# A change to a kernel

A Trainium2 kernel in raw Bass. Each change is traced through the code before it is run; then its result is given, and at the end why.

## The inputs

From the reference program:

~~~python
kernel_name = 'mk_recurrent_d1_jaxref_r4_6bab86'
~~~

The reference program's inputs, by name, type and shape:

~~~text
L0_attn_x: float32 [2, 2048, 256]
L0_attn_in_proj_w: float32 [1024, 256]
L0_attn_conv_w: float32 [512, 4]
L0_attn_conv_b: float32 [512]
L0_attn_x_proj_w: float32 [48, 512]
L0_attn_dt_proj_w: float32 [512, 16]
L0_attn_dt_proj_b: float32 [512]
L0_attn_A_log: float32 [512, 16]
L0_attn_D: float32 [512]
L0_attn_out_proj_w: float32 [256, 512]
L0_attn_mlp_w1: float32 [1024, 256]
L0_attn_mlp_w2: float32 [256, 1024]
L0_ffn_gate_w: float32 [256, 8]
L0_ffn_gate_b: float32 [8]
L0_ffn_w1: float32 [8, 256, 1024]
L0_ffn_b1: float32 [8, 1024]
L0_ffn_w2: float32 [8, 1024, 256]
L0_ffn_b2: float32 [8, 256]
~~~

## The kernel

This version passes the check below. Parts that the changes do not touch are left out, as marked.

~~~python
from contextlib import ExitStack
import concourse.bass as bass
from concourse import mybir
F32 = mybir.dt.float32
I32 = mybir.dt.int32
ALU = mybir.AluOpType
ACT = mybir.ActivationFunctionType
AX_X = mybir.AxisListType.X
P = 128
BATCH, SEQ, DM = 2, 2048, 256
DI = 2 * DM
NS = 16
RK = 16
XD = RK + 2 * NS
TAPS = 4
NE, HID = 8, 1024
BT = 512
NB = BATCH * SEQ // BT
NT = BT // P
AT = NB * NT
KC = DM // P
DC = DI // P
HC = HID // P
SLOTS = 256
TILES = (2 * BATCH * SEQ + NE * (SLOTS - 1)) // SLOTS
ZTILES = TILES + 1
LN_EPS = 1e-5
RMS_EPS = 1.1920929e-07
P_CONVW = 0
P_CONVB = P_CONVW + DC * TAPS
P_DTB = P_CONVB + DC
P_D = P_DTB + DC
P_ALOG = P_D + DC
P_GATE = P_ALOG + NS * DC
P_XPROJ = P_GATE + KC * NE
P_END = P_XPROJ + DC * XD
W1_COLS = KC * HID + HC
A_USES = ["TR0", "TR1", "IN0", "IN1", "IN2", "IN3", "XD", "CT", "DT0", "DT1", "DT2", "DT3"]
C_USES = (["YT%d" % c for c in range(DC)] + ["Z%d" % c for c in range(DC)] + ["OUT0", "OUT1", "T10", "T11"]
          + [w % q for q in range(2) for w in ("M1%d0", "M1%d1", "M1%d2", "M1%d3", "M2%d0", "M2%d1")])
M_USES = ["UP0", "UP1", "UP2", "UP3", "MT", "DN0", "DN1"]
PRE_AC = NB * KC
PRE_M = 4
PER_BODY = 6
FIRST_BODY = 1
assert PER_BODY * (NB - 1 - FIRST_BODY) < TILES <= PER_BODY * (NB - FIRST_BODY)
assert PRE_AC % 2 == 0 and len(A_USES) % 2 == 0 and len(C_USES) % 2 == 0 and PER_BODY * len(M_USES) % 2 == 0
A_WORK = (["LOADX", "XR", "TR0", "TR1", "HALO", "IN0", "IN1", "IN2", "CV0", "IN3", "SL0", "CV1", "SL1", "CV2",
           "SL2", "CV3", "SL3", "HKEEP", "XD", "BOUT", "CT", "DT0", "DT1", "DT2", "DT3", "SP", "DT", "DTU"])
C_WORK = (["LOADN"] + ["YT%d" % c for c in range(DC)] + ["Z%d" % c for c in range(DC)]
          + ["OUT0", "OUT1", "RMS", "NORM", "T10", "T11"]
          + [w % q for q in range(2) for w in ("M1%d0", "M1%d1", "M1%d2", "M1%d3", "M2%d0", "M2%d1")] + ["STORE"])
M_WORK = ["UP0", "UP1", "UP2", "UP3", "MT", "DN0", "DN1", "NEXT"]
def spread(work, first, last):
    slots = {}
    for i, w in enumerate(work):
        slots.setdefault(first + i * (last - first) // len(work), []).append(w)
    return slots
def schedule(with_c, with_a, tiles):
    n = NS * DC
    c = spread(C_WORK, 5, 42) if with_c else {}
    a = spread(A_WORK, 38, n - 1) if with_a else {}
    m = spread([(w, t) for t in range(tiles) for w in M_WORK], 0, n)
    order = []
    for s in range(NS):
        for k in range(DC):
            i = s * DC + k
            order.append(("S", "SCAN", (s, k)))
            order.append(("Y", "ADD", (s - 1, k)))
            order += [("M", w, t) for w, t in m.get(i, [])]
            order += [("C", w, None) for w in c.get(i, [])]
            order += [("A", w, None) for w in a.get(i, [])]
        order.append(("S", "KEEP", (s, None)))
    return order
def mamba_moe(nc, x, params, weights, w_dt, moe1, moe2, moe_b2, gate_b, mlp, out, b_rows, xn_rows, s_rows,
              slot_x, slot_y):
    with ExitStack() as ctx:
        def sb(name, shape, dtype=F32):
            return ctx.enter_context(nc.sbuf_tensor(name, shape, dtype))
        def sem(name):
            return ctx.enter_context(nc.semaphore(name))
        par = sb("par", [P, P_END])
        wts = sb("wts", [P, KC * 2 * DI + DC * DM])
        w_in = wts[:, 0:KC * 2 * DI].rearrange("p (k n) -> p k n", k=KC)
        w_out = wts[:, KC * 2 * DI:].rearrange("p (k n) -> p k n", k=DC)
        wdt = sb("wdt", [RK, DI])
        wm = sb("wm", [P, KC * HID + HC * DM])
        wm1 = wm[:, 0:KC * HID].rearrange("p (k n) -> p k n", k=KC)
        wm2 = wm[:, KC * HID:].rearrange("p (k n) -> p k n", k=HC)
        ident = sb("ident", [P, P])
        ones = sb("ones", [P, P])
        below = sb("below", [P, P])
        w1 = sb("w1", [P, W1_COLS])
        w1v = w1[:, 0:KC * HID].rearrange("p (k n) -> p k n", k=KC)
        w2 = sb("w2", [P, HC, DM])
        b2row = sb("b2row", [1, DM])
        xs = sb("xs", [P, 2, 2, DM])
        xsT = sb("xsT", [P, KC, SLOTS])
        ys = sb("ys", [P, 2, 2, DM])
        late = sb("late", [P, AT * DM])
        xn_all = late[:, :].rearrange("p (t d) -> p t d", t=AT)
        acc = late[:, 0:2 * NT * DI].rearrange("p (b t d) -> p b t d", b=2, t=NT)
        hid = late[:, 2 * NT * DI:2 * NT * DI + 2 * HC * SLOTS].rearrange("p (b k t) -> p b k t", b=2, k=HC)
        xa = sb("xa", [P, NT, DM])
        x1 = sb("x1", [P, NT, DM])
        xrT = sb("xrT", [P, 2, KC, BT])
        xpad = sb("xpad", [P, DC, TAPS - 1 + BT])
        x1T = xpad[:, 0:KC, 0:BT]
        xc = sb("xc", [P, 2, DC, BT])
        dt = sb("dt", [P, 2, DC, BT])
        dtu = sb("dtu", [P, 2, DC, BT])
        xdT = sb("xdT", [XD, BT])
        xdt = sb("xdt", [P, 2, NT, XD])
        th = sb("th", [P, 2, BT])
        halo = sb("halo", [P, 2, DC, TAPS - 1])
        carry = sb("carry", [P, 2, NS * DC])
        h = sb("h", [P, 2, DC, BT])
        bb = sb("bb", [P, 2, BT])
# ... lines 119 to 136 left out
        AE = AT * NE
# ... lines 138 to 141 left out
        EARLY, GATEB, RED, CNT, COUNTS, NTILE, ENDS, BASE, STEPS, TI, EF = 0, 64, 72, 104, 112, 240, 248, 256, 264, 280, 328
# ... lines 143 to 156 left out
        decay = ctx.enter_context(nc.psum_tensor("decay", [P, 2, BT], F32))
        hT = ctx.enter_context(nc.psum_tensor("hT", [P, 2, DI], F32))
        ac = ctx.enter_context(nc.psum_tensor("ac", [P, 2, 512], F32))
        mo = ctx.enter_context(nc.psum_tensor("mo", [P, 2, 512], F32))
# ... lines 161 to 194 left out
        dbu_ready = sem("dbu_ready")
        scanned = sem("scanned")
        carried = sem("carried")
        hT_ready = sem("hT_ready")
        y_added = sem("y_added")
        x1_in = sem("x1_in")
# ... lines 201 to 206 left out
        m_tanh = sem("m_tanh")
        s_out = sem("s_out")
        w1_in = sem("w1_in")
        w2_in = sem("w2_in")
        xs_in = [sem("xs_in0"), sem("xs_in1")]
        ys_out = [sem("ys_out0"), sem("ys_out1")]
        gathered = [sem("gathered0"), sem("gathered1")]
        sx_in = [sem("sx_in0"), sem("sx_in1")]
        d_scaled = sem("d_scaled")
        d_mixed = sem("d_mixed")
        d_gate = sem("d_gate")
        d_prod = sem("d_prod")
        d_ready = sem("d_ready")
        stored = [sem("stored0"), sem("stored1")]
        x_t = x.rearrange("(b h t p) d -> h b p t d", b=BATCH, t=NT, p=P)
        out_t = out.rearrange("(b h t p) d -> h b p t d", b=BATCH, t=NT, p=P)
        xn_t = xn_rows.rearrange("(m p t) d -> m p (t d)", p=P, t=NT)
        s_t = s_rows.rearrange("(m p t) d -> m p (t d)", p=P, t=NT)
        slot_x_t = slot_x.rearrange("(i p r) d -> i p (r d)", p=P, r=2)
        slot_y_t = slot_y.rearrange("(i p r) d -> i p (r d)", p=P, r=2)
        def flat3(ap):
            return ap.rearrange("p t d -> p (t d)")
        def before_a(m):
            if isinstance(m, int) and m == 0:
                return PRE_AC // 2
            return m * ((len(A_USES) + len(C_USES)) // 2) + (PRE_AC - len(C_USES)) // 2
        def before_c(m):
            last = isinstance(m, int) and m == NB - 1
            a_uses = NB * len(A_USES) // 2 if last else (m + 2) * (len(A_USES) // 2)
            return a_uses + m * (len(C_USES) // 2) + PRE_AC // 2
        def before_m(n):
            return (n - FIRST_BODY) * (PER_BODY * len(M_USES) // 2) + PRE_M // 2
        def full(eng, sems, before, u):
            eng.wait_ge(sems[u % 2], before + (u // 2 + 1))
        def free(eng, sems, before, u):
            eng.wait_ge(sems[u % 2], before + (u // 2 + 1))
        def read_out(eng, sems, before, u):
            eng.wait_ge(sems[u % 2], before + (u // 2 + 2))
        def apart(eng):
            eng.sem_inc(aside, 1)
        def walk(eng, do):
            def body(n, p, with_c, with_a, tiles):
                for kind, name, i in schedule(with_c, with_a, tiles):
                    if kind == "S":
                        do(kind, name, i, n, p)
                    elif kind == "Y" and i[0] >= 0:
                        do(kind, name, i, n, p)
                    elif kind == "Y" and with_c:
                        do(kind, name, (NS - 1, i[1]), n - 1, 1 - p)
                    elif kind == "C":
                        do(kind, name, i, n - 1, 1 - p)
                    elif kind == "A":
                        do(kind, name, i, n + 1, 1 - p)
                    elif kind == "M":
                        do(kind, name, i, n, p)
            for name in A_WORK:
                do("A", name, None, 0, 0)
            body(0, 0, False, True, 0)
            do("M", "START", None, 0, 0)
            with eng.Fori(0, (NB - 2) // 2) as i:
                body(i * 2 + 1, 1, True, True, PER_BODY)
                body(i * 2 + 2, 0, True, True, PER_BODY)
            body(NB - 1, 1, True, False, TILES - PER_BODY * (NB - 1 - FIRST_BODY))
            for k in range(DC):
                do("Y", "ADD", (NS - 1, k), NB - 1, 1)
            for name in C_WORK:
                do("C", name, None, NB - 1, 1)
        CONSTS = 14
        STATS = 2 * NB + 5
        AE = AT * NE
        neg_a = par[:, P_ALOG:P_ALOG + NS * DC]
        def x_dst(g):
            return xn_all[:, g * NT:(g + 1) * NT, :]
        def is_last_tile(m, i):
            return int(isinstance(m, int) and (m - FIRST_BODY) * PER_BODY + i == TILES - 1)
        def store(sp, g):
            sp.wait_ge(d_ready, g + 1)
            sp.dma_start(out_t[g // 2, g % 2], sx[:, g % 2, 0]).then_inc(stored[g % 2], 16)
        def finish(dve, g):
            b = g % 2
            dve.wait_ge(d_gate, g + 1)
            dve.wait_ge(sx_in[b], 32 * (g // 2 + 1))
            nc.vector.tensor_tensor(sx[:, b, 0], sx[:, b, 0], gy[:, b, 0], ALU.mult).then_inc(d_prod, 1)
            dve.wait_ge(d_prod, g + 1)
            nc.vector.tensor_tensor(sx[:, b, 0], sx[:, b, 0], sx[:, b, 1], ALU.add).then_inc(d_ready, 1)
        block = ctx.enter_context(nc.Block())
        @block.sync
        def _(sp):
# ... lines 295 to 311 left out
            def load_first(i):
                apart(sp)
                e = sp.value_load(eid[0:1, bass.ds(i, 1)], min_val=0, max_val=NE - 1)
                sp.dma_start(w1[:, :], moe1[bass.ds(e, 1)].rearrange("a p n -> p (a n)")).then_inc(w1_in, 16)
            def load_second(i):
                apart(sp)
                e = sp.value_load(eid[0:1, bass.ds(i, 1)], min_val=0, max_val=NE - 1)
                sp.dma_start(w2[:, :, :].rearrange("p k n -> p (k n)"),
                             moe2[bass.ds(e, 1)].rearrange("a p n -> p (a n)")).then_inc(w2_in, 16)
                sp.dma_start(b2row[:, :], moe_b2[bass.ds(e, 1)]).then_inc(w2_in, 16)
            def load_rows(i, slot):
                sp.dma_start(xs[:, slot, :, :].rearrange("p r d -> p (r d)"),
                             slot_x_t[bass.ds(i, 1)].rearrange("a p n -> p (a n)")).then_inc(xs_in[slot], 16)
            def load_b(m, s):
                sp.dma_start(bb[:, s % 2, :], b_rows[bass.ds(m * NS + s, 1), :].rearrange("a t -> (a t)")
                             .partition_broadcast(P)).then_inc(bb_in[s % 2], 16)
            def do(kind, name, i, m, p):
                if kind == "S" and name == "SCAN" and i[1] == 0:
                    s = i[0]
                    if s == 0:
                        sp.wait_ge(b_out, m * 16 + 16)
                        apart(sp)
                        if not (isinstance(m, int) and m == 0):
                            sp.wait_ge(dbu_ready, m * (NS * DC))
                        else:
                            sp.wait_ge(routed, 2)
                        load_b(m, 0)
                        load_b(m, 1)
                    elif s < NS - 1:
                        sp.wait_ge(dbu_ready, m * (NS * DC) + s * DC)
                        load_b(m, s + 1)
                elif kind == "A" and name == "LOADX":
                    if isinstance(m, int) and m == 1:
                        full(sp, ac_full, before_a(0), A_USES.index("TR1"))
                    elif not isinstance(m, int):
                        full(sp, ac_full, before_c(m - 2), C_USES.index("T11"))
                    sp.dma_start(flat3(xa[:, :, :]), xn_t[bass.ds(m, 1)].rearrange("a p n -> p (a n)")).then_inc(xa_in, 16)
                elif kind == "C" and name == "LOADN":
                    sp.wait_ge(s_out, m * 16 + 16)
                    if isinstance(m, int) is False or m == 0:
                        sp.wait_ge(routed, 2)
                    sp.dma_start(flat3(x1[:, :, :]), xn_t[bass.ds(m, 1)].rearrange("a p n -> p (a n)")).then_inc(x1_in, 16)
                elif kind == "C" and name == "STORE":
                    read_out(sp, ac_free, before_c(m), C_USES.index("M210"))
                    read_out(sp, ac_free, before_c(m), C_USES.index("M211"))
                    sp.dma_start(s_t[bass.ds(m, 1)].rearrange("a p n -> p (a n)"), flat3(x1[:, :, :])).then_inc(s_out, 16)
                elif kind == "M":
                    if name == "START":
                        sp.wait_ge(scattered, 16 * 2 * AT)
                        load_first(0)
                        load_rows(0, 0)
                        load_second(0)
                        load_rows(1, 1)
                        return
                    tile = (m - FIRST_BODY) * PER_BODY + i
                    last = isinstance(m, int) and tile == TILES - 1
                    if name == "MT" and not last:
                        read_out(sp, mo_free, before_m(m), i * len(M_USES) + M_USES.index("UP3"))
                        load_first(tile + 1)
                    elif name == "NEXT" and not last:
                        full(sp, mo_full, before_m(m), i * len(M_USES) + M_USES.index("DN1"))
                        load_second(tile + 1)
                        if not (isinstance(m, int) and tile == TILES - 2):
                            load_rows(tile + 2, i % 2)
            walk(sp, do)
            for g in range(NB):
                if g == 0:
                    sp.wait_ge(scanned, NB * NS * DC + 2)
                    sp.wait_ge(s_out, 16 + 16 * (NB - 1))
                if g == NB - 1:
# ... lines 382 to 393 left out
        def _(pool):
            def iota(dst, pattern, cm=0):
                nc.gpsimd.iota(dst, pattern, base=0, channel_multiplier=cm,
                               allow_small_or_imprecise_dtypes=True).then_inc(consts, 1)
# ... lines 398 to 416 left out
            def scatter(j):
                for k in range(2):
                    pool.indirect_dma_start(
                        out=slot_x, out_offset=bass.IndirectOffsetOnAxis(ap=slots[:, k, j:j + 1], axis=0),
                        in_=xn_all[:, j, :], in_offset=None).then_inc(scattered, 16)
            def do(kind, name, i, m, p):
                if kind == "S" and name == "SCAN":
                    s, c = i
                    first = isinstance(m, int) and m == 0
                    if first and s == 0 and c == 0:
                        pool.wait_ge(routed, 2)
                        pool.wait_ge(zero_out, 16 * (ZTILES * SLOTS * DM // (2048 * P)))
                        for j in range(AT):
                            scatter(j)
                    if s == 0 and c == 0:
                        pool.wait_ge(dtu_ready, m + 1)
                    if c == 0:
                        pool.wait_ge(bb_in[s % 2], m * (NS * 8) + (s // 2 * 16 + 16))
                    pool.wait_ge(scanned, m * (NS * DC) + (s * DC + c + 1))
                    nc.gpsimd.tensor_tensor(dbu[:, c % 2, :], dtu[:, p, c, :], bb[:, s % 2, :],
                                            ALU.mult).then_inc(dbu_ready, 1)
            walk(pool, do)
            for g in range(NB):
                if g == 0:
                    pool.wait_ge(scanned, NB * NS * DC + 2)
                    for b in range(2):
                        pool.wait_ge(ys_out[b], 16 * ((TILES + 1 - b) // 2) + 16)
                if g >= 2:
                    pool.wait_ge(d_prod, g - 1)
                for t in range(NT):
                    for k in range(2):
                        pool.indirect_dma_start(
                            out=gy[:, g % 2, k, t, :], out_offset=None, in_=slot_y,
                            in_offset=bass.IndirectOffsetOnAxis(ap=slots[:, k, g * NT + t:g * NT + t + 1], axis=0)
                        ).then_inc(gathered[g % 2], 16)
        @block.scalar
        def _(act):
# ... lines 454 to 465 left out
            nc.scalar.activation(lg, lg, ACT.Exp).then_inc(router_exp, 1)
            def do(kind, name, i, m, p):
                if kind == "S" and name == "SCAN":
                    s, c = i
                    if s == 0 and c == 0:
                        act.wait_ge(dt_ready, m + 1)
                        act.wait_ge(neg_a_ready, 2)
                    act.wait_ge(scanned, m * (NS * DC) + (s * DC + c + 1))
                    nc.scalar.activation(decay[:, c % 2, :], dt[:, p, c, :], ACT.Exp,
                                         scale=par[:, P_ALOG + s * DC + c:P_ALOG + s * DC + c + 1]).then_inc(decay_ready, 1)
                elif kind == "A":
# ... lines 477 to 491 left out
                    elif name == "XD":
                        u = A_USES.index(name)
                        if not (isinstance(m, int) and m == 0):
                            act.wait_ge(b_out, m * 16)
                        full(act, ac_full, b, u)
                        nc.scalar.copy(xdT[:, :], ac[0:XD, u % 2, :]).then_inc(ac_free[u % 2], 1)
                    elif name == "BOUT":
                        read_out(act, ac_free, b, A_USES.index("XD"))
                        act.dma_start(b_rows[bass.ds(m * NS, NS), :], xdT[RK:RK + NS, :]).then_inc(b_out, 16)
                    elif name[:2] == "DT" and len(name) == 3 and name[2] != "U":
                        c = int(name[2])
                        u = A_USES.index(name)
# ... lines 504 to 526 left out
                    elif name[:2] == "M1":
                        u = C_USES.index(name)
                        full(act, ac_full, b, u)
                        nc.scalar.activation(th[:, u % 2, :], ac[:, u % 2, :], ACT.Tanh, scale=0.5).then_inc(m_tanh, 1)
                elif kind == "M":
                    if name == "START":
                        for r in range(2):
                            full(act, mo_full, 0, 2 + r)
                            nc.scalar.copy(xsT[:, :, r:SLOTS:2], mo[:, r, 0:KC * P].rearrange("p (k t) -> p k t", k=KC)
                                           ).then_inc(mo_free[r], 1)
                        return
                    b = before_m(m)
                    if name[:2] == "UP":
                        pair = int(name[2])
                        u = i * len(M_USES) + M_USES.index(name)
                        full(act, mo_full, b, u)
                        for j in range(2):
                            hc = 2 * pair + j
                            last = nc.scalar.activation(hid[:, 0, hc, :], mo[:, u % 2, j * SLOTS:(j + 1) * SLOTS],
                                                        ACT.Relu, bias=w1[:, KC * HID + hc:KC * HID + hc + 1])
                        last.then_inc(mo_free[u % 2], 1)
                    elif name == "MT":
                        u = i * len(M_USES) + M_USES.index(name)
                        if is_last_tile(m, i):
                            return
                        full(act, mo_full, b, u)
                        nc.scalar.copy(xsT[:, :, :].rearrange("p k (t r) -> p k r t", r=2),
                                       mo[:, u % 2, :].rearrange("p (k r t) -> p k r t", k=KC, r=2)).then_inc(mo_free[u % 2], 1)
                    elif name[:2] == "DN":
                        r = int(name[2])
                        u = i * len(M_USES) + M_USES.index(name) - is_last_tile(m, i)
                        if r == 0:
                            act.wait_ge(ys_out[i % 2], (m - FIRST_BODY) * (16 * PER_BODY // 2) + (i // 2 * 16 + 16))
                        full(act, mo_full, b, u)
                        nc.scalar.copy(ys[:, i % 2, r, :], mo[:, u % 2, 0:DM]).then_inc(mo_free[u % 2], 1)
                        if r == 1:
                            tile = (m - FIRST_BODY) * PER_BODY + i
                            read_out(act, mo_free, b, u)
                            act.dma_start(slot_y_t[bass.ds(tile, 1)].rearrange("a p n -> p (a n)"),
                                          ys[:, i % 2, :, :].rearrange("p r d -> p (r d)")).then_inc(ys_out[i % 2], 16)
            walk(act, do)
            for g in range(NB):
                act.wait_ge(gathered[g % 2], 16 * 2 * NT * (g // 2 + 1))
                for t in range(NT):
                    j = g * NT + t
                    last = nc.scalar.mul(gy[:, g % 2, 0, t, :], gy[:, g % 2, 0, t, :], gates[:, 0, j:j + 1])
                last.then_inc(d_scaled, 1)
                act.wait_ge(d_mixed, g + 1)
                nc.scalar.activation(gy[:, g % 2, 0], gy[:, g % 2, 0], ACT.Silu).then_inc(d_gate, 1)
        @block.tensor
        def _(pe):
            pe.wait_ge(params_in, 64)
            pe.wait_ge(consts, CONSTS)
            for g in range(NB):
                pe.wait_ge(xn_ready, g * NT + NT)
                for k in range(KC):
                    u = g * KC + k
                    free(pe, ac_free, 0, u)
                    for j in range(NT):
                        last = pe.transpose(ac[:, u % 2, j * P:j * P + P], xn_all[:, g * NT + j, k * P:k * P + P], ident[:, :])
                    last.then_inc(ac_full[u % 2], 1)
                for k in range(KC):
                    read_out(pe, ac_free, 0, g * KC + k)
                for j in range(NT):
                    t = g * NT + j
                    for k in range(KC):
                        last = pe.matmul(mo[:, 0, t * NE:t * NE + NE], xrT[:, g % 2, k, j * P:j * P + P],
                                         par[:, P_GATE + k * NE:P_GATE + k * NE + NE], start=(k == 0), stop=(k == KC - 1))
            last.then_inc(mo_full[0], 1)
            pe.wait_ge(router, 12)
            pe.matmul(mo[:, 1, 0:AE], below[:, :], sel, start=True, stop=True)
            pe.matmul(mo[:, 1, AE:2 * AE], ones[:, :], sel, start=True, stop=True).then_inc(mo_full[1], 1)
            def products(dst, lhs, rhs, n):
                for k in range(n):
                    last = pe.matmul(dst, lhs(k), rhs(k), start=(k == 0), stop=(k == n - 1))
                return last
            def transposes(dst, pieces):
                for j, src in enumerate(pieces):
                    last = pe.transpose(dst[:, j * P:j * P + P], src, ident[:, :])
                return last
            def do(kind, name, i, m, p):
                if kind == "Y":
                    s, j = i
                    if j == 0:
                        pe.wait_ge(scanned, m * (NS * DC) + (s * DC + DC + 2))
                    pe.wait_ge(y_added, m * (NS * NT) + (s * NT + j + 1))
                    transposes(hT[:, j % 2, :], [h[:, s % 2, c, j * P:j * P + P] for c in range(DC)]).then_inc(hT_ready, 1)
                elif kind == "A" and name in A_USES:
                    u = A_USES.index(name)
                    b = before_a(m)
# ... lines 617 to 635 left out
                    elif name == "CT":
                        read_out(pe, ac_free, b, A_USES.index("XD"))
                        free(pe, ac_free, b, u)
                        apart(pe)
                        for j in range(NT):
                            last = pe.transpose(dst[:, j * XD:j * XD + XD], xdT[:, j * P:j * P + P], ident[0:XD, 0:XD])
                    else:
                        c = int(name[2])
                        free(pe, ac_free, b, u)
                        last = pe.matmul(dst, wdt[:, c * P:c * P + P], xdT[0:RK, :], start=True, stop=True)
                    last.then_inc(ac_full[u % 2], 1)
                elif kind == "C" and name in C_USES:
                    u = C_USES.index(name)
                    b = before_c(m)
                    dst = ac[:, u % 2, :]
                    if name[:2] == "YT":
                        c = int(name[2])
                        if c == 0:
                            pe.wait_ge(y_added, m * (NS * NT) + (NS * NT + 2))
                        free(pe, ac_free, b, u)
                        last = transposes(dst, [acc[:, p, j, c * P:c * P + P] for j in range(NT)])
# ... lines 657 to 675 left out
                    elif name[:2] == "M1":
                        q, pair = int(name[2]), int(name[3])
                        if q == 0 and pair == 0:
                            pe.wait_ge(wm_in, 16)
                            read_out(pe, ac_free, b, C_USES.index("T10"))
                            read_out(pe, ac_free, b, C_USES.index("T11"))
                        free(pe, ac_free, b, u)
                        for r in range(2):
                            hc = 2 * pair + r
                            last = products(dst[:, r * 256:r * 256 + 256], lambda k: wm1[:, k, hc * P:hc * P + P],
                                            lambda k: x1T[:, k, q * 256:q * 256 + 256], KC)
                    else:
                        q, r = int(name[2]), int(name[3])
                        if r == 0:
# ... lines 690 to 694 left out
                elif kind == "M":
# ... lines 696 to 707 left out
                    if name[:2] == "UP":
                        pair = int(name[2])
                        if pair == 0:
                            if i == 0:
                                read_out(pe, mo_free, b, -1)
                                read_out(pe, mo_free, b, -2)
                            else:
                                read_out(pe, mo_free, b, (i - 1) * len(M_USES) + M_USES.index("MT"))
                            pe.wait_ge(w1_in, tile * 16 + 16)
# ... lines 717 to 721 left out
                    elif name == "MT":
# ... lines 723 to 727 left out
                        last = transposes(mo[:, u % 2, :], [xs[:, (i + 1) % 2, r, k * P:k * P + P]
                                                            for k in range(KC) for r in range(2)])
                    else:
                        r = int(name[2])
                        if r == 0:
# ... lines 733 to 742 left out
                    last.then_inc(mo_full[u % 2], 1)
            walk(pe, do)
        @block.vector
        def _(dve):
# ... lines 747 to 750 left out
            dve.wait_ge(consts, CONSTS)
            nc.vector.tensor_scalar(par[:, P_CONVW:P_DTB], par[:, P_CONVW:P_DTB], 0.5, None, ALU.mult).then_inc(halved, 1)
            for g in range(NB):
                dve.wait_ge(x_in[g], 16)
# ... lines 755 to 762 left out
            dve.wait_ge(stats, n)
            nc.vector.tensor_scalar(ms[:, :], mv[:, :, 1], LN_EPS, None, ALU.add).then_inc(stats, 1)
            dve.wait_ge(stats, n + 1)
            nc.vector.reciprocal(roots[:, 0, :], ms[:, :]).then_inc(stats, 1)
            dve.wait_ge(stats, n + 2)
            nc.vector.tensor_tensor(ms[:, :], mv[:, :, 1], roots[:, 0, :], ALU.mult).then_inc(stats, 1)
            dve.wait_ge(stats, n + 3)
            nc.vector.tensor_scalar(ms[:, :], ms[:, :], RMS_EPS, None, ALU.add).then_inc(stats, 1)
            dve.wait_ge(stats, n + 4)
            nc.vector.reciprocal(roots[:, 1, :], ms[:, :]).then_inc(stats, 1)
# ... lines 773 to 777 left out
            def step(ins):
                done[0] += 1
                ins.then_inc(router, 1)
                dve.wait_ge(router, done[0])
            def by_te(a):
                return a.rearrange("p (t e) -> p t e", e=NE)
            def over_e(a, n=AT):
                return a.rearrange("p (t a) -> p t a", a=1).broadcast_to([P, n, NE])
            def over_t(a, n=AT):
                return a.rearrange("p (a e) -> p a e", a=1).broadcast_to([P, n, NE])
# ... lines 788 to 806 left out
            step(nc.vector.tensor_reduce(rank, cmp.rearrange("p (t f) -> p t f", f=NE), AX_X, ALU.add))
            nc.vector.tensor_scalar(m0, rank, 0.0, None, ALU.is_equal)
            nc.vector.tensor_scalar(m1, rank, 1.0, None, ALU.is_equal)
            step(nc.vector.tensor_scalar(sel, rank, 1.5, None, ALU.is_lt))
            step(nc.vector.tensor_tensor(rank, m0, prob, ALU.mult))
            step(nc.vector.tensor_reduce(gates[:, 0, :], by_te(rank), AX_X, ALU.add))
            step(nc.vector.tensor_tensor(rank, m1, prob, ALU.mult))
            step(nc.vector.tensor_reduce(gates[:, 1, :], by_te(rank), AX_X, ALU.add))
            full(dve, mo_full, 0, 1)
            step(nc.vector.tensor_copy(tot.rearrange("p (e t) -> p e t", e=NE),
                                       mo[:, 1, AE:2 * AE].rearrange("p (t e) -> p e t", e=NE)))
            step(nc.vector.tensor_tensor_scan(incl, seg, tot, 0.0, ALU.mult, ALU.add))
            counts = incl.rearrange("p (e t) -> p e t", e=NE)[:, :, AT - 1:AT].broadcast_to([P, NE, 16])
            c3 = cnt.rearrange("p (e f) -> p e f", e=NE)
            step(nc.vector.tensor_tensor(c3, counts, steps.rearrange("p (a f) -> p a f", a=1).broadcast_to([P, NE, 16]),
                                         ALU.is_gt))
            step(nc.vector.tensor_reduce(ntile, c3, AX_X, ALU.add))
            step(nc.vector.tensor_tensor_scan(ends, ones[:, 0:NE], ntile, 0.0, ALU.mult, ALU.add))
            step(nc.vector.tensor_tensor(base_, ends, ntile, ALU.subtract))
            step(nc.vector.tensor_tensor(incl, incl, tot, ALU.subtract))
            i3 = incl.rearrange("p (e t) -> p e t", e=NE)
            step(nc.vector.scalar_tensor_tensor(
                out=i3, in0=base_.rearrange("p (e a) -> p e a", a=1).broadcast_to([P, NE, AT]), scalar=float(SLOTS),
                in1=i3, op0=ALU.mult, op1=ALU.add))
            step(nc.vector.tensor_tensor(by_te(slotf), by_te(mo[:, 1, 0:AE]), incl.rearrange("p (e t) -> p t e", e=NE),
                                         ALU.add))
            dve.sem_inc(mo_free[1], 1)
            step(nc.vector.tensor_tensor(m0, m0, slotf, ALU.mult))
            step(nc.vector.tensor_tensor(m1, m1, slotf, ALU.mult))
            step(nc.vector.tensor_reduce(red, by_te(m0), AX_X, ALU.add))
            step(nc.vector.tensor_copy(slots[:, 0, :], red))
            step(nc.vector.tensor_reduce(red, by_te(m1), AX_X, ALU.add))
            step(nc.vector.tensor_copy(slots[:, 1, :], red))
            step(nc.vector.tensor_tensor(ecmp.rearrange("p (t e) -> p t e", e=NE), over_e(ti, ZTILES),
                                         over_t(ends, ZTILES), ALU.is_ge))
            step(nc.vector.tensor_reduce(ef, ecmp.rearrange("p (t e) -> p t e", e=NE), AX_X, ALU.add))
            step(nc.vector.tensor_scalar(ef, ef, float(NE - 1), None, ALU.min))
            nc.vector.tensor_copy(eid[:, :], ef).then_inc(routed, 1)
            dve.wait_ge(routed, 1)
            dve.sem_inc(routed, 1)
            def do(kind, name, i, m, p):
                if kind == "S" and name == "SCAN":
                    s, c = i
                    if s == 0 and c == 0 and not (isinstance(m, int) and m == 0):
                        dve.wait_ge(carried, m * NS)
                        apart(dve)
                    dve.wait_ge(decay_ready, m * (NS * DC) + (s * DC + c + 1))
                    dve.wait_ge(dbu_ready, m * (NS * DC) + (s * DC + c + 1))
                    nc.vector.tensor_tensor_scan(h[:, s % 2, c, :], decay[:, c % 2, :], dbu[:, c % 2, :],
                                                 carry[:, p, s * DC + c:s * DC + c + 1], ALU.mult, ALU.add
                                                 ).then_inc(scanned, 1)
                elif kind == "S":
                    s = i[0]
                    dve.wait_ge(scanned, m * (NS * DC) + (s * DC + DC + 2))
                    nc.vector.tensor_copy(carry[:, p, s * DC:s * DC + DC], h[:, s % 2, :, BT - 1]).then_inc(carried, 1)
                elif kind == "Y":
                    s, j = i
                    dve.wait_ge(hT_ready, m * (NS * NT) + (s * NT + j + 1))
                    c_col = xdt[:, p, j, RK + NS + s:RK + NS + s + 1]
                    if s == 0:
                        if isinstance(m, int) and m == 0 and j == 0:
                            dve.wait_ge(scattered, 16 * 2 * AT)
                        nc.vector.tensor_scalar(acc[:, p, j, :], hT[:, j % 2, :], c_col, None, ALU.mult).then_inc(y_added, 1)
                    else:
                        nc.vector.scalar_tensor_tensor(out=acc[:, p, j, :], in0=hT[:, j % 2, :], scalar=c_col,
                                                       in1=acc[:, p, j, :], op0=ALU.mult, op1=ALU.add).then_inc(y_added, 1)
                elif kind == "A":
                    b = before_a(m)
                    if name == "XR":
                        dve.wait_ge(xa_in, m * 16 + 16)
                        for t in range(NT):
                            last = nc.vector.tensor_scalar(xa[:, t, :], xa[:, t, :], roots[:, 1, bass.ds(m * NT + t, 1)],
                                                           None, ALU.mult)
                        last.then_inc(xr_ready, 1)
                    elif name == "HALO":
                        if not isinstance(m, int) or m >= 2:
                            dve.wait_ge(halo_kept, m)
                        nc.vector.tensor_copy(xpad[:, :, 0:TAPS - 1], halo[:, p, :, :]).then_inc(halo_in, 1)
                    elif name[:2] == "CV":
                        c = int(name[2])
                        read_out(dve, ac_free, b, A_USES.index("IN%d" % c))
                        if c == 0:
                            dve.wait_ge(halo_in, m + 1)
                            dve.wait_ge(halved, 1)
                        w = [par[:, P_CONVW + c * TAPS + k:P_CONVW + c * TAPS + k + 1] for k in range(TAPS)]
                        nc.vector.tensor_scalar(xc[:, p, c, :], xpad[:, c, 0:BT], w[0], par[:, P_CONVB + c:P_CONVB + c + 1],
                                                ALU.mult, ALU.add).then_inc(conv, 1)
# ... lines 894 to 915 left out
                elif kind == "C":
# ... lines 917 to 941 left out
                                                ac[:, u % 2, :].rearrange("p (t d) -> p t d", t=2), ALU.add
                                                ).then_inc(ac_free[u % 2], 1)
                    elif name == "RMS":
                        read_out(dve, ac_free, b, C_USES.index("OUT0"))
                        read_out(dve, ac_free, b, C_USES.index("OUT1"))
                        for t in range(NT):
                            last = nc.vector.bn_stats(cst[:, t, :], x1[:, t, :])
                        last.then_inc(rms, 1)
                        dve.wait_ge(rms, m * 6 + 1)
                        apart(dve)
                        for t in range(NT):
                            last = nc.vector.bn_aggr(cmv[:, t, :], cst[:, t, :])
                        last.then_inc(rms, 1)
                        dve.wait_ge(rms, m * 6 + 2)
                        nc.vector.tensor_tensor(cms[:, :], cmv[:, :, 0], cmv[:, :, 0], ALU.mult).then_inc(rms, 1)
                        dve.wait_ge(rms, m * 6 + 3)
                        nc.vector.tensor_tensor(cms[:, :], cms[:, :], cmv[:, :, 1], ALU.add).then_inc(rms, 1)
                        dve.wait_ge(rms, m * 6 + 4)
                        nc.vector.tensor_scalar(cms[:, :], cms[:, :], RMS_EPS, None, ALU.add).then_inc(rms, 1)
                        dve.wait_ge(rms, m * 6 + 5)
                        nc.vector.reciprocal(croot[:, :], cms[:, :]).then_inc(rms, 1)
                    elif name == "NORM":
                        dve.wait_ge(c_root, m + 1)
                        for t in range(NT):
                            last = nc.vector.tensor_scalar(xa[:, t, :], x1[:, t, :], croot[:, t:t + 1], None, ALU.mult)
                        last.then_inc(x1r_ready, 1)
                    elif name[:2] == "M1":
                        q, pair = int(name[2]), int(name[3])
                        u = C_USES.index(name)
                        dve.wait_ge(m_tanh, m * HC + (q * (HC // 2) + pair + 1))
                        nc.vector.scalar_tensor_tensor(
                            out=hid[:, 1, 2 * pair:2 * pair + 2, :].rearrange("p r t -> p (r t)"), in0=th[:, u % 2, :],
                            scalar=1.0, in1=ac[:, u % 2, :], op0=ALU.add, op1=ALU.mult).then_inc(ac_free[u % 2], 1)
                    elif name[:2] == "M2":
                        q, r = int(name[2]), int(name[3])
                        u = C_USES.index(name)
                        full(dve, ac_full, b, u)
                        nc.vector.scalar_tensor_tensor(out=x1[:, 2 * q + r, :], in0=ac[:, u % 2, 0:DM], scalar=0.5,
                                                       in1=x1[:, 2 * q + r, :], op0=ALU.mult, op1=ALU.add
                                                       ).then_inc(ac_free[u % 2], 1)
            walk(dve, do)
            for g in range(NB):
                b = g % 2
                dve.wait_ge(d_scaled, g + 1)
                for t in range(NT):
                    j = g * NT + t
                    last = nc.vector.scalar_tensor_tensor(out=gy[:, b, 0, t, :], in0=gy[:, b, 1, t, :],
                                                          scalar=gates[:, 1, j:j + 1], in1=gy[:, b, 0, t, :],
                                                          op0=ALU.mult, op1=ALU.add)
                last.then_inc(d_mixed, 1)
                if g >= 1:
                    finish(dve, g - 1)
            finish(dve, NB - 1)
def kernel(**inputs):
    import numpy as np
    import concourse.bacc as bacc
    from concourse.bass_utils import run_bass_kernel_spmd
    def a(name):
        return np.asarray(inputs[name])
    def rows(m):
        k = m.shape[0] // P
        return m.reshape(k, P, -1).transpose(1, 0, 2).reshape(P, -1)
    arrays = {
        "x": a("L0_attn_x").reshape(BATCH * SEQ, DM),
        "params": np.concatenate([
            rows(a("L0_attn_conv_w")), rows(a("L0_attn_conv_b").reshape(DI, 1)), rows(a("L0_attn_dt_proj_b").reshape(DI, 1)),
            rows(a("L0_attn_D").reshape(DI, 1)), a("L0_attn_A_log").reshape(DC, P, NS).transpose(1, 2, 0).reshape(P, -1),
            rows(a("L0_ffn_gate_w")), rows(a("L0_attn_x_proj_w").T)], axis=1),
        "weights": np.concatenate([rows(a("L0_attn_in_proj_w").T), rows(a("L0_attn_out_proj_w").T)], axis=1),
        "w_dt": a("L0_attn_dt_proj_w").T,
        "moe1": np.stack([np.concatenate([rows(a("L0_ffn_w1")[e]), rows(a("L0_ffn_b1")[e].reshape(HID, 1))], axis=1)
                          for e in range(NE)]),
        "moe2": np.stack([rows(a("L0_ffn_w2")[e]) for e in range(NE)]),
        "moe_b2": a("L0_ffn_b2"),
        "gate_b": a("L0_ffn_gate_b"),
        "mlp": np.concatenate([rows(a("L0_attn_mlp_w1").T), rows(a("L0_attn_mlp_w2").T)], axis=1),
    }
    arrays = {k: np.ascontiguousarray(v) for k, v in arrays.items()}
    nc = bacc.Bacc("TRN2", target_bir_lowering=False, num_devices=1)
    args = [nc.dram_tensor(k, v.shape, F32, kind="ExternalInput").ap() for k, v in arrays.items()]
    out = nc.dram_tensor("out", (BATCH * SEQ, DM), F32, kind="ExternalOutput").ap()
    def scratch(name, shape):
        return nc.dram_tensor(name, shape, F32, kind="Internal").ap()
    mamba_moe(nc, *args, out, scratch("b_rows", (NB * NS, BT)), scratch("xn_rows", (BATCH * SEQ, DM)),
              scratch("s_rows", (BATCH * SEQ, DM)), scratch("slot_x", (ZTILES * SLOTS, DM)),
              scratch("slot_y", (TILES * SLOTS, DM)))
# ... lines 1028 to 1030 left out
~~~

## The check

Each version is built for the chip and then run in the instruction-level simulator with its race detector on. The run must end, and the outputs must be finite and agree with the reference within bounds. A version can fail by a data race, a semaphore race, a deadlock, NaN or inf, wrong values, a read of memory that it has not written, or a refusal by the build. The simulator fills memory that was never written with NaN and refuses most reads of bytes that still belong to an earlier tile.

## Change 1, to the kernel above

~~~diff
--- before.py
+++ after.py
@@ -56,21 +56,25 @@
     for i, w in enumerate(work):
         slots.setdefault(first + i * (last - first) // len(work), []).append(w)
     return slots
-def schedule(with_c, with_a, tiles):
+LATER = {"act": {"M": 1, "C": 1, "A": 1}, "dve": {"Y": 1, "M": 1, "C": 1, "A": 1}}
+def schedule(with_c, with_a, tiles, later):
     n = NS * DC
-    c = spread(C_WORK, 5, 42) if with_c else {}
-    a = spread(A_WORK, 38, n - 1) if with_a else {}
-    m = spread([(w, t) for t in range(tiles) for w in M_WORK], 0, n)
+    work = {"C": spread(C_WORK, 5, 42) if with_c else {}, "A": spread(A_WORK, 38, n - 1) if with_a else {},
+            "M": spread([(w, t) for t in range(tiles) for w in M_WORK], 0, n)}
     order = []
-    for s in range(NS):
-        for k in range(DC):
-            i = s * DC + k
-            order.append(("S", "SCAN", (s, k)))
-            order.append(("Y", "ADD", (s - 1, k)))
-            order += [("M", w, t) for w, t in m.get(i, [])]
-            order += [("C", w, None) for w in c.get(i, [])]
-            order += [("A", w, None) for w in a.get(i, [])]
-        order.append(("S", "KEEP", (s, None)))
+    for i in range(n + 2):
+        if i < n:
+            order.append(("S", "SCAN", (i // DC, i % DC)))
+        for kind in ("Y", "M", "C", "A"):
+            j = i - later.get(kind, 0)
+            if kind == "Y" and 0 <= j < n:
+                order.append(("Y", "ADD", (j // DC - 1, j % DC)))
+            elif kind == "M":
+                order += [("M", w, t) for w, t in work["M"].get(j, [])]
+            elif kind in "CA":
+                order += [(kind, w, None) for w in work[kind].get(j, [])]
+        if i % DC == DC - 1 and i < n:
+            order.append(("S", "KEEP", (i // DC, None)))
     return order
 def mamba_moe(nc, x, params, weights, w_dt, moe1, moe2, moe_b2, gate_b, mlp, out, b_rows, xn_rows, s_rows,
               slot_x, slot_y):
@@ -244,9 +248,9 @@
             eng.wait_ge(sems[u % 2], before + (u // 2 + 2))
         def apart(eng):
             eng.sem_inc(aside, 1)
-        def walk(eng, do):
+        def walk(eng, do, later={}):
             def body(n, p, with_c, with_a, tiles):
-                for kind, name, i in schedule(with_c, with_a, tiles):
+                for kind, name, i in schedule(with_c, with_a, tiles, later):
                     if kind == "S":
                         do(kind, name, i, n, p)
                     elif kind == "Y" and i[0] >= 0:
@@ -564,7 +568,7 @@
                             read_out(act, mo_free, b, u)
                             act.dma_start(slot_y_t[bass.ds(tile, 1)].rearrange("a p n -> p (a n)"),
                                           ys[:, i % 2, :, :].rearrange("p r d -> p (r d)")).then_inc(ys_out[i % 2], 16)
-            walk(act, do)
+            walk(act, do, LATER["act"])
             for g in range(NB):
                 act.wait_ge(gathered[g % 2], 16 * 2 * NT * (g // 2 + 1))
                 for t in range(NT):
@@ -850,6 +854,9 @@
                     if s == 0 and c == 0 and not (isinstance(m, int) and m == 0):
                         dve.wait_ge(carried, m * NS)
                         apart(dve)
+                    if c == 0 and (s >= 2 or not (isinstance(m, int) and m == 0)):
+                        dve.wait_ge(hT_ready, m * (NS * NT) + (s - 1) * NT)
+                        apart(dve)
                     dve.wait_ge(decay_ready, m * (NS * DC) + (s * DC + c + 1))
                     dve.wait_ge(dbu_ready, m * (NS * DC) + (s * DC + c + 1))
                     nc.vector.tensor_tensor_scan(h[:, s % 2, c, :], decay[:, c % 2, :], dbu[:, c % 2, :],
@@ -979,7 +986,7 @@
                         nc.vector.scalar_tensor_tensor(out=x1[:, 2 * q + r, :], in0=ac[:, u % 2, 0:DM], scalar=0.5,
                                                        in1=x1[:, 2 * q + r, :], op0=ALU.mult, op1=ALU.add
                                                        ).then_inc(ac_free[u % 2], 1)
-            walk(dve, do)
+            walk(dve, do, LATER["dve"])
             for g in range(NB):
                 b = g % 2
                 dve.wait_ge(d_scaled, g + 1)
~~~

### Trace

1. The diff, hunk by hunk.
   - `schedule` takes `later` and walks `i in range(n + 2)`. `SCAN` stays at slot i; `Y`, `M`, `C`, `A` come from slot `i - later`; `KEEP` closes each group of four.
   - `walk` takes `later={}` and hands it on.
   - The scalar engine gets M, C, A one slot later.
   - DVE gets a new wait on `hT_ready` before `SCAN` with c == 0, plus one `apart`. It concerns `h[:, s % 2]`.
   - DVE gets Y, M, C, A one slot later.
   - No buffer, bank, semaphore name or shape is new.

2. Is the order unchanged for SP, Pool and PE, which pass no `later`? n = 64.
   - At i = 5: SCAN (1,1), Y (0,1), M, C, A of slot 5, as before. At i = 7, `i % DC == DC - 1` puts KEEP (1) last, as before.
   - At i = 64 and 65 there is no SCAN, Y fails `0 <= j < n`, and M's last start is 47*64//48 = 62. A's last slot is 38 + 27*25//28 = 62, and C ends at 5 + 27*37//28 = 40.
   - A rejected Y falls through to `kind in "CA"`, which is false for "Y". The lists are identical.

3. Is anything lost or doubled on DVE with lag 1? i = 0 gives j = -1, so nothing. i = 1 gives Y (-1,0), and i = 64 gives Y (14,3). i = 65 gives j = 64, which is rejected. Each item appears once, and the body drains before the next body's SCAN 0. With `tiles` = 0 in body 0, `spread([])` is empty. TILES = 10232//256 = 39, so the last body has 3 tiles, also drained.

4. What did the old order protect? PE's Y (s-2, 3) reads `h[:, s % 2, c, ...]` for all c. The old DVE ran that Y, with its `hT_ready` wait, before SCAN (s,0) rewrote `h[:, s % 2]`. Now SCAN (s,0) comes first and Y (s-2,3) follows it. The new wait must replace it.
   - m = 0, s = 2: the wait is 0 + 1*4 = 4, the count after Y (0,3) (`s * NT + j + 1` = 4).
   - m = 3, s = 0: 192 - 4 = 188 = 2*64 + 14*4 + 4, the last read of `h[:, 0]` in chunk 2. s = 1: 192, after Y (15,3) of chunk 2, which reads `h[:, 1]`.
   - m = 7, s = 15: 448 + 56 = 504, after Y (13,3).
   - m = 0, s = 0 and 1 have no wait; PE has read neither half yet. c = 1 to 3 follow c = 0 on the same in-order DVE queue, as the Trainium skill's PSUM page states for VectorE.
   The overwrite of `h` is closed by `dve.wait_ge(hT_ready, m * (NS * NT) + (s - 1) * NT)`.

5. Can that wait deadlock? Take s = 2, m = 0. PE reaches Y (0,3) at slot 7, waiting for `y_added` >= 0 + 3 + 1 = 4. The waits carry an offset of two (`scanned` ... `+ DC + 2` shows the same convention), so two adds are needed, (0,0) and (0,1). Lagged DVE runs slot 5's Y at i = 6, before SCAN (2,0) at i = 8. For m >= 1 and s = 1, PE's Y (15,3) sits at slot 3 and needs the add of slot 1, run at DVE i = 2, before i = 4. Both are satisfied.

6. PE items of slots up to 4s-2 stand before that Y. They need bank frees from ACT and DVE items of slots up to 4s-2. DVE has run those by i = 4s-1. ACT runs them at i = 4s-1 after decay (4s-1), whose `scanned` wait needs scan 4s-3 under the offset; DVE has issued it. PE's M, C, A of slot 4s-1 come after Y in its list, so they are not in the path. There is no cycle.

7. Does SP form one? An SP item of slot t may need an ACT or DVE item of slot t, now behind SCAN (t+1). For t = 4s-1, that scan needs `bb` for s. SP issued it at slot 4(s-1) by `load_b(m, s + 1)`, three slots before t. Steps 0 and 1 of a chunk are loaded at the body's head, when the previous body is drained on both lagged engines. The path is acyclic.

8. DVE's own scan needs decay (t+1). ACT must first finish items of slot t-1, which need PE items of slot t-1 and DVE items up to t-1, issued at DVE i = t. PE's Y of slot t-1 needs scans already issued. This closes too.

9. KEEP now precedes Y and items of slot 4s+3. It waits `scanned` >= m*64 + 4s + 6, all four scans of s by the offset, and its carry is guarded in the next body by `carried >= m * NS`. Its read of `h` comes before the adds (s,0) and (s,1), which PE waits for in `y_added` before the Y (s,3) whose `hT_ready` count SCAN (s+2) waits for.

10. Are double buffers touched across the lag?
   - `acc`: Y (15,*) of the previous chunk runs at DVE i = 1 to 4. PE's YT0 at slot 5 waits `NS * NT + 2` more adds, i.e. all of them. The chain from add (s-1,j) to add (s,j) still passes through PE's two-add wait and `hT_ready`.
   - `xdt[:, 1-p]` is rewritten about slot 56, long after i = 4.
   - `dt`, `dtu`: A writes half 1-p while scans read half p; the last DTU is at DVE i = 63, before the next body.
   - `x1T` over `xpad`: C and A keep their mutual order, since both lag by one on ACT and DVE and by none on PE.
   - `mo`, `ac`: PE waits on counted frees, in unchanged use order, so no bank is shared by two engines at once.

11. Are the semaphores sound? `hT_ready` is incremented only by PE, monotonically, so no other increment can satisfy the new wait. `apart` increments `aside`, and no printed line waits on it. The value m*64 - 4 in the loop is at least 60; `before_a` already builds a negative constant, (16 - 24)//2 = -4. The omitted DVE and ACT lines of C and A were not traced; their order relative to one another is unchanged.

12. The tail: after body 7, DVE has run Y (14,3) at i = 64, then Y (15,k) and C run explicitly on every engine. Pool's wait `NB * NS * DC + 2` is met, and `ys_out` covers the lagged M stores.

13. Forecast: the riskiest new access is SCAN (s,0) writing `h[:, s % 2]` ahead of DVE's own Y (s-2,3), closed by the exact `hT_ready` count in step 4. The lag forms no cycle in steps 5 to 8. What remains is a hidden reliance in omitted lines; a pass is expected.

Verdict before the run: it passes the check (chance of passing: 90 in 100).

### Result

The version passed the check.

## Why change 1 passed

A near version failed with a data race:

~~~text
RaceCondition: Single-core race (core 0)
WRITE(h) without proper synchronization with prior op READ(h) which is PE instruction #171, but this WRITE is only synchronized with PE instructions through #170.
Prior Instruction I-4675 :  PE Matmult wait:S[y_added]>=4 out=[dt.float32@hT_set+512:[[1024, 128], [1, 128]]] in=[dt.float32@ident_set:[[128, 128], [1, 128]], dt.float32@h_set+384:[[4096, 128], [1, 128]]] start_tensor_calc=True stop_tensor_calc=True is_transpose=True tile_size=(128, 128) tile_position=(0, 0) 
[cut]
~~~

From that version to this one:

~~~diff
--- before.py
+++ after.py
@@ -855,4 +855,7 @@
                         dve.wait_ge(carried, m * NS)
                         apart(dve)
+                    if c == 0 and (s >= 2 or not (isinstance(m, int) and m == 0)):
+                        dve.wait_ge(hT_ready, m * (NS * NT) + (s - 1) * NT)
+                        apart(dve)
                     dve.wait_ge(decay_ready, m * (NS * DC) + (s * DC + c + 1))
                     dve.wait_ge(dbu_ready, m * (NS * DC) + (s * DC + c + 1))
~~~

The change could most easily have broken at the reuse of `h[:, s % 2]`. With DVE's `Y` work one slot later, `SCAN` (s,0) is issued before DVE's add (s-2,3). That add's `hT_ready` wait used to show that PE had finished reading this half. The line `dve.wait_ge(hT_ready, m * (NS * NT) + (s - 1) * NT)` supplies that count instead. For m = 0, s = 2 it is 4, reached when PE's transposes (0,3) complete.

The near version lacks only that wait and its `apart`. Before `SCAN` (2,0), DVE's last add was (0,2), which waits for 3. The message fits: the prior read is a transpose with `wait:S[y_added]>=4`, from `s * NT + j + 1` at s = 0, j = 3. It reads `h_set+384`, which is half 0, c = 0, column 3*128. The write is ordered only through PE #170. The message is cut before any writing instruction is shown; `SCAN` (2,0) is likely.

The wait forms no cycle: PE's (0,3) needs two real adds under the offset of two, and DVE issues add (0,1) in iteration 6, before iteration 8. The rule comes from the code and the message: when one compute engine writes what another compute engine reads, the writer must be synchronized with the reader's engine through its last read.

The trace in hindsight. The forecast was right. Step 4 decided it by naming the `h` half and recounting the wait as 4, 188, 192 and 504, all of which hold; steps 5 to 8 closed the cycle question. Step 10 is false in "PE's YT0 at slot 5": `YT0` has index 1 in the 28-item `C_WORK`, so its slot is 5 + 37//28 = 6, and slot 5 holds `LOADN`. The conclusion stands, since the `y_added` wait asks for all 64 adds of the chunk. Steps 5 and 6 inferred the offset of two without its priming lines, and step 11 left the omitted C and A lines untraced. The pass settles both doubts for the simulator only; no chip run is shown.

To carry over. When one engine's consumer work is delayed past its next write to a double buffer, find which wait in that work had covered the other engine's last read, and check that the write now waits for that read's exact count without needing work issued behind it.
